# A change to a kernel

A Trainium2 kernel in Tile. Each change is traced through the code before it is run; then its result is given, and at the end why.

## The inputs

From the reference program:

~~~python
kernel_name = 'mk_decoder_preln_d1_seqx_r2_7c1945'
~~~

The reference program's inputs, by name, type and shape:

~~~text
x: float32 [4, 1024, 512]
ctx_768: float32 [4, 1024, 384]
L0_attn_Wa: float32 [512, 16]
L0_attn_ba: float32 [16]
L0_attn_We: float32 [512, 16]
L0_attn_be: float32 [16]
L0_attn_Wi: float32 [512, 512]
L0_attn_Wo: float32 [512, 512]
L0_attn_Wv: float32 [512, 512]
L0_attn_Wout: float32 [512, 512]
L0_attn_chi: float32 [16]
L0_attn_beta_p: float32 [16]
L0_attn_iv_p: float32 [16]
L0_attn_ov_p: float32 [16]
L0_xattn_Wq: float32 [512, 512]
L0_xattn_bq: float32 [512]
L0_xattn_Wk: float32 [384, 512]
L0_xattn_bk: float32 [512]
L0_xattn_Wv: float32 [384, 512]
L0_xattn_bv: float32 [512]
L0_xattn_Wo: float32 [512, 512]
L0_xattn_bo: float32 [512]
L0_ffn_Win: float32 [512, 64]
L0_ffn_bin_: float32 [64]
L0_ffn_W1: float32 [64, 16]
L0_ffn_b1: float32 [64, 16]
L0_ffn_W2: float32 [64, 16]
L0_ffn_b2: float32 [64]
L0_ffn_Wout: float32 [64, 512]
L0_ffn_bout: float32 [512]
~~~

## The kernel

This version passes the check below. Parts that the changes do not touch are left out, as marked.

~~~python
import math
from contextlib import ExitStack
import concourse.bass as bass
import concourse.tile as tile
from concourse import mybir
from concourse.bass import ds, ts
from concourse.masks import make_identity
from concourse._compat import with_exitstack
F32 = mybir.dt.float32
U32 = mybir.dt.uint32
AF = mybir.ActivationFunctionType
ALU = mybir.AluOpType
AX = mybir.AxisListType
P = 128
B, T, D = 4, 1024, 512
H, DH = 16, 32
NPR = H // 2
HG = 4
NT = T // P
NC = D // P
CKV = 384
NCK = CKV // P
HALF = 512
M, INNER = 64, 16
NF = M * INNER // P
VW = DH + 2
# ... lines 27 to 34 left out
def decoder_kernel(ctx: ExitStack, tc: tile.TileContext, a: dict, out: bass.AP):
    nc = tc.nc
    keep = ctx.enter_context(tc.tile_pool(name="keep", bufs=1))
    flag = keep.tile([1, 1], I32, name="flag")
    moderate_path(tc, a, out, flag)
    again = nc.values_load(flag[0:1, 0:1], min_val=0, max_val=1, skip_runtime_bounds_check_because="0 or 1")
    with tc.If(again > 0):
        general_path(tc, a, out)
def moderate_path(tc: tile.TileContext, a: dict, out: bass.AP, flag: bass.AP):
    nc = tc.nc
    x = a["x"]
    with ExitStack() as st:
        enter = st.enter_context
        const = enter(tc.tile_pool(name="mconst", bufs=1))
        dram = enter(tc.tile_pool(name="mdram", bufs=1, space=bass.MemoryType.DRAM))
# ... lines 50 to 72 stand in the diff
            "q0": (a["attn_Wi"], NC), "k0": (a["attn_Wo"], NC), "v0": (a["attn_Wv"], NC),
            "q1": (a["xattn_Wq"], NC), "k1": (a["xattn_Wk"], NCK), "v1": (a["xattn_Wv"], NCK),
            "o1": (a["xattn_Wo"], NC),
        }
        def load_w(which):
            w = wp.tile([P, NC, D], F32, tag="w", name="w")
            if which == "o0":
                nc.sync.dma_start(w, wout_d)
            else:
# ... lines 82 to 95 stand in the diff
            hp = p1.tile([P, 4, NC], F32, name="hp")
            nc.scalar.dma_start(hp, a["headp"])
            sg = p1.tile([P, 3, NC], F32, name="sg")
            nc.scalar.activation(sg, hp[:, 0:3, :], AF.Exp, scale=-1.0)
            nc.vector.tensor_scalar(sg, sg, 1.0, None, ALU.add)
            nc.vector.reciprocal(sg, sg)
            gain = p1.tile([P, NC], F32, name="gain")
            nc.scalar.activation(gain, hp[:, 3, :], AF.Tanh)
            nc.vector.tensor_tensor(gain, gain, sg[:, 1, :], ALU.mult)
            nc.vector.tensor_tensor(gain, gain, sg[:, 2, :], ALU.mult)
            ang = p1.tile([P, 2, NC], F32, name="ang")
            nc.vector.tensor_scalar(ang[:, 0, :], sg[:, 0, :], -1.0, 0.5, ALU.mult, ALU.add)
            nc.vector.tensor_scalar(ang[:, 1, :], sg[:, 0, :], -1.0, 1.0, ALU.mult, ALU.add)
            nc.vector.tensor_tensor(ang[:, 1, :], ang[:, 1, :], sg[:, 0, :], ALU.min)
            cs = p1.tile([P, 2, NC], F32, name="cs")
            nc.scalar.activation(cs, ang, AF.Sin, scale=math.pi)
            for i in range(2):
                nc.vector.tensor_tensor(cs[:, i, :], cs[:, i, :], gain, ALU.mult)
            for c in range(NC):
                rot = p1.tile([P, P], F32, tag="rot", name="rot")
                nc.vector.tensor_scalar(rot, rotj, cs[:, 1, c : c + 1], None, ALU.mult)
                nc.vector.scalar_tensor_tensor(rot, ident, cs[:, 0, c : c + 1], rot, ALU.mult, ALU.add)
                pw = bank()
                nc.tensor.matmul(pw, lhsT=rot, rhs=wraw[:, c, :], start=True, stop=True)
                nc.vector.tensor_copy(wraw[:, c, :], pw)
# ... lines 121 to 167 stand in the diff
            mv = p2.tile([P, n, 2], F32, tag="bnmv", name="bnmv")
            for i in range(n):
                nc.vector.bn_stats(s6[:, i, :], xt[:, i, :])
                nc.vector.bn_aggr(mv[:, i, :], s6[:, i, :])
            return mv, rsqrt(mv, n)
        def rsqrt(mv, n):
            ve = p2.tile([P, n], F32, tag="ve", name="ve")
            nc.vector.tensor_scalar(ve, mv[:, :, 1], EPS, None, ALU.add)
            yi = p2.tile([P, n], I32, tag="yi", name="yi")
            nc.vector.tensor_scalar(yi, ve.bitcast(I32), 1, None, ALU.logical_shift_right)
            nc.vector.tensor_scalar(yi, yi, -1.0, float(MAGIC), ALU.mult, ALU.add)
            y = yi.bitcast(F32)
            w = p2.tile([P, n], F32, tag="nw", name="nw")
            for _ in range(4):
                nc.vector.scalar_tensor_tensor(w, y, -0.5, y, ALU.mult, ALU.mult)
                nc.vector.tensor_tensor(w, w, ve, ALU.mult)
                nc.vector.scalar_tensor_tensor(y, w, 1.5, y, ALU.add, ALU.mult)
            return y
        def normalized(to, xt, mv, rs, i):
            nc.vector.tensor_scalar(to, xt, mv[:, i, 0:1], rs[:, i : i + 1], ALU.subtract, ALU.mult)
        order = [(ph, b) for ph in range(2) for b in range(B)]
# ... lines 189 to 195 stand in the diff
                    nc.sync.dma_start(
                        t[:, 0:NCK, :],
                        a["ctxT"][b].rearrange("(c p) t -> p c t", p=P)[:, :, hf * HALF : (hf + 1) * HALF],
                    )
                    me["ctx", hf] = t
# ... lines 201 to 337 stand in the diff
            steps = []
            late = []
            def scores(g, kt):
                q, k = me["q", hf], me["k"]
                es = []
                for i in range(2):
                    s = ps.tile([P, 2, HALF], F32, tag="s", name="s")
                    for j in range(2):
                        r = slice((2 * i + j) * DH, (2 * i + j + 1) * DH)
                        nc.tensor.matmul(
                            s[:, j, :], lhsT=k[r, g, ts(kt, P)], rhs=q[r, g, :], start=True, stop=True
                        )
                    e = p4.tile([P, 2, HALF], F32, tag="e", name="e")
                    nc.scalar.activation(e, s, AF.Exp, scale=SCALE)
# ... lines 352 to 392 stand in the diff
                    if late:
                        late.pop(0)()
                    late.append(lambda: finish(g, kt, es))
                return f
            def finish(g, kt, es):
                times(g, kt, es)
                if kt == NT - 1:
                    normalize(g)
            for g in range(HG):
                for kt in range(NT):
                    steps.append(step(g, kt))
            steps.append(lambda: late.pop(0)())
            return steps
# ... lines 406 to 417 stand in the diff
                        nc.sync.dma_start(r, x[b][tt * P : (tt + 1) * P, :])
                    else:
                        nc.sync.dma_start(r, x1_d[b][tt])
# ... lines 421 to 455 stand in the diff
                res["xnT"] = p1.tile([P, NC, HALF], F32, tag="fxnT", name="fxnT")
            def tr(t):
                def f():
                    tp = bank()
                    for c in range(NC):
                        nc.tensor.transpose(tp[:, ts(c, P)], res["xn"][:, t, ts(c, P)], ident)
                    nc.vector.tensor_copy(res["xnT"][:, :, ts(t, P)], tp.rearrange("p (c t) -> p c t", c=NC))
                return f
            def inputs():
                ss = bank()
                for c in range(NC):
                    for k in range(2):
                        nc.tensor.matmul(
                            ss[k * M : (k + 1) * M, 0 : 2 * P], lhsT=win[:, c, :],
                            rhs=res["xnT"][:, c, k * 2 * P : (k + 1) * 2 * P],
                            start=(c == 0), stop=(c == NC - 1),
                        )
                sT = p2.tile([P, 2 * P], F32, tag="sT", name="sT", bufs=1)
                nc.vector.tensor_copy(sT, ss[:, 0 : 2 * P])
                res["s"] = sT
                res["g"] = p2.tile([P, 2 * P], F32, tag="g", name="g", bufs=1)
            def hidden(h):
                def f():
                    hid = p2.tile([P, 2 * P], F32, tag="hid", name="hid")
                    nc.scalar.activation(
                        hid, res["s"], AF.Relu, bias=units[:, 1, h : h + 1], scale=units[:, 0, h : h + 1]
                    )
                    if h == 0:
                        nc.vector.tensor_scalar(res["g"], hid, units[:, 2, 0:1], fb[:, 1:2], ALU.mult, ALU.add)
                    else:
                        nc.vector.scalar_tensor_tensor(
                            res["g"], hid, units[:, 2, h : h + 1], res["g"], ALU.mult, ALU.add
                        )
                return f
            def outputs(t):
                def f():
                    po = [bank(), bank()]
                    for k in range(2):
                        nc.tensor.matmul(
                            po[k], lhsT=res["g"][k * M : (k + 1) * M, ts(t, P)], rhs=wout[k * M : (k + 1) * M, :],
                            start=True, stop=True,
                        )
                    for k in range(2):
                        i = 2 * k + t
                        nc.vector.tensor_tensor(res[i], po[k], res[i], ALU.add)
# ... lines 501 to 520 stand in the diff
                f()
                upto = (n + 1) * len(fill) // len(main)
# ... lines 523 to 543 stand in the diff
    nc = tc.nc
    x = a["x"]
    const = ctx.enter_context(tc.tile_pool(name="const", bufs=1))
    dram = ctx.enter_context(tc.tile_pool(name="dram", bufs=1, space=bass.MemoryType.DRAM))
    ps = ctx.enter_context(tc.tile_pool(name="ps", bufs=3, space=bass.MemoryType.PSUM))
    psav = ctx.enter_context(tc.tile_pool(name="psav", bufs=2, space=bass.MemoryType.PSUM))
    def stile():
        return ps.tile([P, 2, HALF], F32, tag="s", name="s")
    x1_d = [[dram.tile([P, 2, D], F32, tag=f"x1_{b}_{t}", name="x1_d") for t in range(NT // 2)] for b in range(B)]
    z_d = [[dram.tile([P, 2, D], F32, tag=f"z_{b}_{t}", name="z_d") for t in range(NT // 2)] for b in range(B)]
    ident = const.tile([P, P], F32, name="ident")
    make_identity(nc, ident)
    nclamp = const.tile([P, 1], F32, name="nclamp")
    nc.gpsimd.memset(nclamp, -CLAMP)
    eps_t = const.tile([P, 1], F32, name="eps_t")
    nc.gpsimd.memset(eps_t, EPS)
    u_d = [dram.tile([1, D], F32, tag=f"u_{b}", name="u_d") for b in range(B)]
    nanmark = const.tile([P, B * NPR], F32, name="nanmark")
    invn = const.tile([P, 1], F32, name="invn")
    nc.gpsimd.memset(invn, 1.0 / T)
    def layernorm(xt, pool, n, to=None):
        to = xt if to is None else to
        st = pool.tile([P, n, 6], F32, tag="bnst", name="bnst")
        mv = pool.tile([P, n, 2], F32, tag="bnmv", name="bnmv")
        for i in range(n):
            nc.vector.bn_stats(st[:, i, :], xt[:, i, :])
            nc.vector.bn_aggr(mv[:, i, :], st[:, i, :])
        rs = pool.tile([P, n], F32, tag="rstd", name="rstd")
        nc.scalar.activation(rs, mv[:, :, 1], AF.Sqrt, bias=eps_t)
        nc.vector.reciprocal(rs, rs)
        for i in range(n):
            nc.vector.tensor_scalar(
                to[:, i, :], xt[:, i, :], mv[:, i, 0:1], rs[:, i : i + 1], ALU.subtract, ALU.mult
            )
    def attention_phases():
        with ExitStack() as st:
            enter = st.enter_context
            wp = enter(tc.tile_pool(name="wp", bufs=1))
            p1 = enter(tc.tile_pool(name="p1", bufs=1))
            p2 = enter(tc.tile_pool(name="p2", bufs=2))
            ep = enter(tc.tile_pool(name="ep", bufs=8))
            def load_w(tag, src, n):
                w = wp.tile([P, NC, D], F32, tag=tag, name=tag)
                nc.sync.dma_start(w[:, 0:n, :], src.rearrange("(c p) f -> p c f", p=P))
                return w
            W = {}
# ... lines 590 to 592 left out
            wae = wp.tile([P, NC, 2 * H], F32, name="wae")
            nc.scalar.dma_start(wae[:, :, 0:H], a["attn_Wa"].rearrange("(c p) h -> p c h", p=P))
            nc.scalar.dma_start(wae[:, :, H:], a["attn_We"].rearrange("(c p) h -> p c h", p=P))
            bae = wp.tile([P, 2 * H], F32, name="bae")
            nc.scalar.dma_start(bae[:, 0:H], a["attn_ba"].partition_broadcast(P))
            nc.scalar.dma_start(bae[:, H:], a["attn_be"].partition_broadcast(P))
            wraw = p1.tile([P, NC, T], F32, tag="AT", name="wraw")
# ... lines 600 to 628 left out
            bqk = wp.tile([2 * DH, 2, NPR], F32, name="bqk")
            nc.scalar.dma_start(bqk, a["bqk"])
            bv_bc = wp.tile([P, D], F32, name="bv_bc")
            nc.scalar.dma_start(bv_bc, a["xattn_bv"].partition_broadcast(P))
            bo_bc = wp.tile([P, D], F32, name="bo_bc")
            nc.scalar.dma_start(bo_bc, a["xattn_bo"].partition_broadcast(P))
            qas, kps = [], []
            for i in range(2):
                qas.append(wp.tile([P, T], F32, tag=f"qa{i}", name="qa"))
                kp = wp.tile([P, 2, T], F32, tag=f"kp{i}", name="kp")
                nc.gpsimd.memset(kp, 0.0)
                for k in range(2):
                    row = (2 + k) * DH
# ... lines 642 to 644 left out
            def x_in(ph, b, hb):
                xt = p1.tile([P, 4, D], F32, tag="xin", name="xin")
# ... lines 647 to 652 left out
            def load_ctx(b):
                cur["ctx_next"] = p1.tile([P, NCK, T], F32, tag="ctxT", name="ctxT")
                nc.sync.dma_start(cur["ctx_next"], a["ctxT"][b].rearrange("(c p) t -> p c t", p=P))
            order = [(ph, b) for ph in range(2) for b in range(B)]
            following = dict(zip(order, order[1:]))
            def first_steps(ph, b, pr):
                steps = []
                me = {"qa": qas[pr % 2], "kp": kps[pr % 2]}
                def ln_half(hb):
                    xt = cur.pop("xin", None)
                    if xt is None:
                        xt = x_in(ph, b, hb)
                    layernorm(xt, p2, 4)
                    if hb == 0:
                        cur["xnT"] = p1.tile([P, NC, T], F32, tag="xnT", name="xnT")
                    me["xt"] = xt
                def ln_transpose(hb, i):
                    tp = stile().rearrange("p a (c t) -> p (a c) t", c=2)
# ... lines 671 to 681 left out
                def project(what):
                    pj = stile()[0 : 2 * DH]
# ... lines 684 to 693 left out
                    pj = pj.rearrange("p a t -> p (a t)")
                    if what == "q":
                        parts = [(me["qa"][0 : 2 * DH, :], slice(0, 2 * DH))]
                        nc.gpsimd.memset(me["qa"][2 * DH :, :], 0.0)
                    else:
                        parts = [(me["kp"][k * DH : k * DH + DH, k, :], slice(k * DH, k * DH + DH)) for k in range(2)]
                    for dst, r in parts:
                        if ph == 0:
                            nc.scalar.copy(dst, pj[r, :])
                        else:
                            bias = bqk[r, 0 if what == "q" else 1, pr : pr + 1]
# ... lines 705 to 726 left out
                def max_rows():
# ... lines 728 to 732 left out
                    tp = stile()[0 : 2 * DH].rearrange("p a t -> p (a t)")
# ... lines 734 to 753 left out
            def values(ph, b, t2):
# ... lines 755 to 758 left out
                pv = stile()
# ... lines 760 to 768 left out
                for k in range(2):
                    t = 2 * t2 + k
                    pvh = pv[:, k, :].rearrange("p (h d) -> p h d", d=DH)
                    if ph == 0:
                        ex = cur["sig"][:, t, H:].unsqueeze(2).to_broadcast([P, H, DH])
# ... lines 774 to 779 left out
                        nc.gpsimd.tensor_copy(v[:, :, :, DH], cur["sig"][:, :, H:])
# ... lines 781 to 785 left out
                        pm = psav.tile([1, H, DH], F32, tag="av", name="pm")
# ... lines 787 to 792 left out
                        pu = psav.tile([P, NC], F32, tag="av", name="pu")
# ... lines 794 to 800 left out
            def gates(b):
                pg = stile()
                for t in range(NT):
                    for c in range(NC):
                        nc.tensor.matmul(
                            pg[:, 0, ts(t, 2 * H)],
                            lhsT=cur["xnT"][:, c, ts(t, P)],
                            rhs=wae[:, c, :],
                            start=(c == 0),
                            stop=(c == NC - 1),
                        )
                sig = p2.tile([P, NT, 2 * H], F32, tag="sig", name="sig")
                bb = bae.unsqueeze(1).to_broadcast([P, NT, 2 * H])
                pgv = pg[:, 0, 0 : NT * 2 * H].rearrange("p (t h) -> p t h", h=2 * H)
                nc.vector.tensor_tensor(sig, pgv, bb, ALU.add)
                nc.scalar.activation(sig, sig, AF.Exp, scale=-1.0)
                nc.vector.tensor_scalar(sig, sig, 1.0, None, ALU.add)
                nc.vector.reciprocal(sig, sig)
                cur["sig"] = sig
            def second_steps(ph, b, pr, me):
# ... lines 821 to 827 left out
                def bounds(hf):
                    bc = p2.tile([P, 2, HALF], F32, tag="bc", name="bc")
                    for k in range(2):
                        row = k * DH
                        nc.gpsimd.partition_broadcast(bc[:, k, :], me["low"][row : row + 1, ts(hf, HALF)])
                    me["bc"] = bc
                def exps(hf, kt):
# ... lines 835 to 846 left out
                    else:
                        if "acc" not in me:
                            me["acc"] = p2.tile([P, 2 * NT], F32, tag="acc", name="acc")
# ... lines 850 to 871 left out
                    av = psav.tile([P, 2, 4, VW], F32, tag="av", name="av")
# ... lines 873 to 884 left out
                    nc.vector.tensor_tensor(mark, me["acc"], me["acc"], ALU.not_equal)
# ... lines 886 to 911 left out
                        res = p2.tile([P, 2, D], F32, tag="res", name="res")
# ... lines 913 to 929 left out
                        res = p2.tile([P, 2, D], F32, tag="res", name="res")
# ... lines 931 to 936 left out
                    po = psav.tile([1, D], F32, tag="av", name="pm")
# ... lines 938 to 980 left out
    def feedforward():
        with ExitStack() as st:
            enter = st.enter_context
            wp = enter(tc.tile_pool(name="fw", bufs=1))
            p2 = enter(tc.tile_pool(name="f2", bufs=2))
            p3 = enter(tc.tile_pool(name="f3", bufs=3))
            win = wp.tile([P, NC, M], F32, name="win")
            nc.scalar.dma_start(win, a["ffn_Win"].rearrange("(c p) m -> p c m", p=P))
            wout = wp.tile([M + 1, D], F32, name="wout")
            nc.scalar.dma_start(wout[0:M, :], a["ffn_Wout"])
            nc.scalar.dma_start(wout[M : M + 1, :], a["ffn_bout"].unsqueeze(0))
            fb = wp.tile([M, 2], F32, name="fb")
            nc.scalar.dma_start(fb, a["ffb"])
            units = wp.tile([P, 3, NF], F32, name="units")
# ... lines 995 to 1006 left out
                gt = wp.tile([M + 1, HALF], F32, tag=f"gt{i}", name="gt")
                nc.gpsimd.memset(gt[M : M + 1, :], 1.0)
                gts.append(gt)
            ones = wp.tile([P, P], F32, name="ones")
            nc.gpsimd.memset(ones, 1.0)
            pn = psav.tile([P, B * NPR], F32, tag="av", name="pn")
# ... lines 1013 to 1021 left out
                xt = p2.tile([P, 4, D], F32, tag="xt", name="xt")
                z = p2.tile([P, 4, D], F32, tag="z", name="z")
                xn = p2.tile([P, 4, D], F32, tag="xn", name="xn")
# ... lines 1025 to 1033 left out
                xnT = p2.tile([P, NC, HALF], F32, tag="xnT", name="xnT")
# ... lines 1035 to 1040 left out
                ss = psav.tile([M, HALF], F32, tag="av", name="ss")
# ... lines 1042 to 1058 left out
                gp = psav.tile([M, HALF], F32, tag="av", name="gp")
# ... lines 1060 to 1111 left out
~~~

## The check

Each version is built for the chip and then run in the instruction-level simulator with its race detector on. The run must end, and the outputs must be finite and agree with the reference within bounds. A version can fail by a data race, a semaphore race, a deadlock, NaN or inf, wrong values, a read of memory that it has not written, or a refusal by the build. The simulator fills memory that was never written with NaN and refuses most reads of bytes that still belong to an earlier tile. Tile gives a tile its slot at its first write; tiles of one tag take their slots in the order in which the code first writes them, while other ready work may be reordered; a deadlock over slots is found when the kernel is built.

## Change 1, to the kernel above

~~~diff
--- before.py
+++ after.py
@@ -50,23 +50,22 @@
         ps = enter(tc.tile_pool(name="mps", bufs=2, space=bass.MemoryType.PSUM))
         pf = enter(tc.tile_pool(name="mpf", bufs=2, space=bass.MemoryType.PSUM))
         pa = enter(tc.tile_pool(name="mpa", bufs=1, space=bass.MemoryType.PSUM))
-        wp = enter(tc.tile_pool(name="mwp", bufs=2))
+        wp = enter(tc.tile_pool(name="mwp", bufs=3))
         p1 = enter(tc.tile_pool(name="mp1", bufs=1))
         p2 = enter(tc.tile_pool(name="mp2", bufs=2))
+        p3 = enter(tc.tile_pool(name="mp3", bufs=3))
         p4 = enter(tc.tile_pool(name="mp4", bufs=4))
         def bank():
             return pf.tile([P, HALF], F32, tag="f", name="f")
         x1_d = [[dram.tile([P, D], F32, tag=f"mx1_{b}_{t}", name="x1_d") for t in range(NT)] for b in range(B)]
         iap_d = [[dram.tile([H, HALF], F32, tag=f"iap_{b}_{i}", name="iap_d") for i in range(2)] for b in range(B)]
+        sum_d = [dram.tile([2, HG, HALF], F32, tag=f"sum_{i}", name="sum_d") for i in range(4)]
+        rec_d = [dram.tile([HG, HALF], F32, tag=f"rec_{i}", name="rec_d") for i in range(4)]
         wout_d = dram.tile([P, NC, D], F32, name="wout_d")
         ident = const.tile([P, P], F32, name="ident")
         make_identity(nc, ident)
-        ones = const.tile([P, DH], F32, name="ones")
+        ones = const.tile([P, 1], F32, name="ones")
         nc.gpsimd.memset(ones, 1.0)
-        blk = const.tile([P, P], F32, name="blk")
-        nc.gpsimd.memset(blk, 0.0)
-        for j in range(HG):
-            nc.gpsimd.memset(blk[j * DH : (j + 1) * DH, j * DH : (j + 1) * DH], 1.0)
         NS = 2 * B * 2 * HG
         marks = const.tile([P, 2 * NS + B * NT], F32, name="marks")
         W_IN = {
@@ -82,14 +81,18 @@
                 src, n = W_IN[which]
                 nc.sync.dma_start(w[:, 0:n, :], src.rearrange("(c p) f -> p c f", p=P))
             return w
+        x0 = p1.tile([P, 4, D], F32, tag="xin", name="xin")
+        nc.sync.dma_start(x0, x[0].rearrange("(t p) d -> p t d", p=P)[:, 0:4, :])
         wae = const.tile([P, NC, 2 * H], F32, name="wae")
         nc.scalar.dma_start(wae[:, :, 0:H], a["attn_Wa"].rearrange("(c p) h -> p c h", p=P))
         nc.scalar.dma_start(wae[:, :, H:], a["attn_We"].rearrange("(c p) h -> p c h", p=P))
-        bae = const.tile([P, 2 * H], F32, name="bae")
-        nc.scalar.dma_start(bae[:, 0:H], a["attn_ba"].partition_broadcast(P))
-        nc.scalar.dma_start(bae[:, H:], a["attn_be"].partition_broadcast(P))
+        nbae = const.tile([P, 1], F32, name="nbae")
+        for t in range(4):
+            for i, k in enumerate(("attn_ba", "attn_be")):
+                nc.scalar.dma_start(nbae[t * 2 * H + i * H : t * 2 * H + (i + 1) * H, :], a[k].unsqueeze(1))
+        nc.vector.tensor_scalar(nbae, nbae, -1.0, None, ALU.mult)
         def rotate_wout():
-            wraw = wp.tile([P, NC, D], F32, tag="w", name="wraw")
+            wraw = wp.tile([P, NC, D], F32, tag="w", name="w")
             nc.scalar.dma_start(wraw, a["attn_Wout"].rearrange("(c p) f -> p c f", p=P))
             rotj = p1.tile([P, P], F32, name="rotj")
             nc.scalar.dma_start(rotj, a["rotj"])
@@ -121,47 +124,47 @@
             nc.sync.dma_start(wout_d, wraw)
         bqk = const.tile([P, 2, NC], F32, name="bqk")
         for k in range(2):
-            nc.scalar.dma_start(
+            nc.gpsimd.dma_start(
                 bqk[k * 2 * DH : (k + 1) * 2 * DH], a["bqk"].rearrange("p w (c k) -> p w c k", k=2)[:, :, :, k]
             )
         def broadcast(name, v):
             t = const.tile([P, D], F32, name=name)
-            nc.scalar.dma_start(t, v.partition_broadcast(P))
+            nc.gpsimd.dma_start(t, v.partition_broadcast(P))
             return t
-        bv_bc = broadcast("bv_bc", a["xattn_bv"])
+        bvT = const.tile([P, NC], F32, name="bvT")
+        nc.gpsimd.dma_start(bvT, a["xattn_bv"].rearrange("(c p) -> p c", p=P))
         bo_bc = broadcast("bo_bc", a["xattn_bo"])
         bout_bc = broadcast("bout_bc", a["ffn_bout"])
+        def fold_bv(wo):
+            pb = bank()
+            for c in range(NC):
+                nc.tensor.matmul(
+                    pb, lhsT=bvT[:, c : c + 1].to_broadcast([P, P]), rhs=wo[:, c, :],
+                    start=(c == 0), stop=(c == NC - 1),
+                )
+            nc.vector.tensor_tensor(bo_bc, pb, bo_bc, ALU.add)
         win = const.tile([P, NC, M], F32, name="win")
-        nc.scalar.dma_start(win, a["ffn_Win"].rearrange("(c p) m -> p c m", p=P))
+        nc.gpsimd.dma_start(win, a["ffn_Win"].rearrange("(c p) m -> p c m", p=P))
         wout = const.tile([P, D], F32, name="wout")
         fb = const.tile([P, 2], F32, name="fb")
         units = const.tile([P, 3, INNER], F32, name="units")
         per = P // INNER
-        for k in range(2):
+        def load_networks(k):
             r = slice(k * M, (k + 1) * M)
-            nc.scalar.dma_start(wout[r, :], a["ffn_Wout"])
-            nc.scalar.dma_start(fb[r, :], a["ffb"])
+            nc.gpsimd.dma_start(wout[r, :], a["ffn_Wout"])
+            nc.gpsimd.dma_start(fb[r, :], a["ffb"])
             for c in range(NF):
                 for w in range(3):
-                    nc.scalar.dma_start(
+                    nc.gpsimd.dma_start(
                         units[k * M + c * per : k * M + (c + 1) * per, w, :],
                         a["units"].rearrange("(m h) w c -> c w m h", h=INNER)[c, w],
                     )
-        nc.vector.scalar_tensor_tensor(
-            units[:, 1, :], units[:, 0, :], fb[:, 0:1], units[:, 1, :], ALU.mult, ALU.add
-        )
-        gts = []
-        one = p1.tile([1, HALF], F32, tag="gs", name="one")
-        nc.gpsimd.memset(one, 1.0)
-        for i in range(2):
-            gt = const.tile([P, HALF], F32, name=f"gt{i}")
-            nc.gpsimd.memset(gt, 0.0)
-            for j in range(HG):
-                row = j * DH + 1
-                nc.scalar.dma_start(gt[row : row + 1, :], one)
-            gts.append(gt)
-        sums = pa.tile([P, HALF], F32, tag="sm", name="sums")
-        nc.vector.memset(sums, 0.0)
+        def fold_bin():
+            nc.vector.scalar_tensor_tensor(
+                units[:, 1, :], units[:, 0, :], fb[:, 0:1], units[:, 1, :], ALU.mult, ALU.add
+            )
+        acc = pa.tile([P, 2, HALF], F32, tag="acc", name="acc")
+        nc.vector.memset(acc, 0.0)
         S = {}
         def stats(xt, n):
             s6 = p2.tile([P, n, 6], F32, tag="bnst", name="bnst")
@@ -189,7 +192,6 @@
         def pre(u):
             ph, b = order[u]
             me = S[u] = {}
-            steps = []
             def load_ctx(hf):
                 def f():
                     t = p2.tile([P, NC, HALF], F32, tag="inT", name="ctxT")
@@ -201,137 +203,124 @@
                 return f
             def ln(hf):
                 def f():
-                    xt = p2.tile([P, 4, D], F32, tag="xin", name="xin", bufs=1)
-                    if ph == 0:
-                        nc.sync.dma_start(xt, x[b].rearrange("(t p) d -> p t d", p=P)[:, 4 * hf : 4 * hf + 4, :])
-                    else:
-                        for t in range(4):
-                            nc.sync.dma_start(xt[:, t, :], x1_d[b][4 * hf + t])
+                    if u == 0 and hf == 0:
+                        xt = x0
+                    else:
+                        xt = p1.tile([P, 4, D], F32, tag="xin", name="xin")
+                        if ph == 0:
+                            nc.sync.dma_start(xt, x[b].rearrange("(t p) d -> p t d", p=P)[:, 4 * hf : 4 * hf + 4, :])
+                        else:
+                            for t in range(4):
+                                nc.sync.dma_start(xt[:, t, :], x1_d[b][4 * hf + t])
                     mv, rs = stats(xt, 4)
                     for t in range(4):
                         normalized(xt[:, t, :], xt[:, t, :], mv, rs, t)
-                    me["xn"] = xt
-                    me["in", hf] = p2.tile([P, NC, HALF], F32, tag="inT", name="xnT")
+                    me["xn", hf] = xt
                 return f
             def tr(hf, t):
                 def f():
+                    if t == 0:
+                        me["in", hf] = p2.tile([P, NC, HALF], F32, tag="inT", name="xnT")
                     tp = bank()
                     for c in range(NC):
-                        nc.tensor.transpose(tp[:, ts(c, P)], me["xn"][:, t, ts(c, P)], ident)
+                        nc.tensor.transpose(tp[:, ts(c, P)], me["xn", hf][:, t, ts(c, P)], ident)
                     nc.vector.tensor_copy(me["in", hf][:, :, ts(t, P)], tp.rearrange("p (c t) -> p c t", c=NC))
                 return f
             def proj(what, g, hf):
-                cell = {}
                 kind = "ctx" if ph == 1 and what == "k" else "in"
                 n = NCK if kind == "ctx" else NC
-                def part(lo, hi):
-                    def f():
-                        if lo == 0:
-                            if g == 0 and (what == "k" and hf == 0 or what == "q" and hf == 0):
-                                me["w" + what] = load_w(f"{what}{ph}")
-                            cell["p"] = bank()
-                        for c in range(lo, hi):
+                def f():
+                    if g == 0 and hf == 0:
+                        me["w" + what] = load_w(f"{what}{ph}")
+                    pj = bank()
+                    for c in range(n):
+                        nc.tensor.matmul(
+                            pj, lhsT=me["w" + what][:, c, ts(g, P)], rhs=me[kind, hf][:, c, :],
+                            start=(c == 0), stop=(c == n - 1),
+                        )
+                    if what == "k":
+                        if g == 0 and hf == 0:
+                            me["k"] = p2.tile([P, NC, T], F32, tag="k", name="k")
+                        dst = me["k"][:, g, ts(hf, HALF)]
+                    else:
+                        if g == 0:
+                            me["q", hf] = p3.tile([P, NC, HALF], F32, tag="q", name="q")
+                        dst = me["q", hf][:, g, :]
+                    if ph == 0:
+                        nc.vector.tensor_copy(dst, pj)
+                    else:
+                        w = 0 if what == "q" else 1
+                        nc.vector.tensor_scalar(dst, pj, bqk[:, w, g : g + 1], None, ALU.add)
+                return f
+            def gates(hf):
+                def f():
+                    pg = bank()
+                    for c in range(NC):
+                        for t in range(4):
                             nc.tensor.matmul(
-                                cell["p"], lhsT=me["w" + what][:, c, ts(g, P)], rhs=me[kind, hf][:, c, :],
-                                start=(c == 0), stop=(c == n - 1),
+                                pg[t * 2 * H : (t + 1) * 2 * H, 0:P], lhsT=wae[:, c, :],
+                                rhs=me["in", hf][:, c, ts(t, P)], start=(c == 0), stop=(c == NC - 1),
                             )
-                        if hi == n:
-                            if what == "k":
-                                if "k" not in me:
-                                    me["k"] = p2.tile([P, NC, T], F32, tag="k", name="k")
-                                dst = me["k"][:, g, ts(hf, HALF)]
-                            else:
-                                if ("q", hf) not in me:
-                                    me["q", hf] = p4.tile([P, NC, HALF], F32, tag="q", name="q")
-                                dst = me["q", hf][:, g, :]
-                            if ph == 0:
-                                nc.vector.tensor_copy(dst, cell["p"])
-                            else:
-                                w = 0 if what == "q" else 1
-                                nc.vector.tensor_scalar(dst, cell["p"], bqk[:, w, g : g + 1], None, ALU.add)
-                    return f
-                return [part(0, 2), part(2, n)]
-            def gates(hf):
-                def f():
-                    pg = bank()
+                    gi = p2.tile([P, P], F32, tag="gi", name="gi")
+                    nc.scalar.activation(gi, pg[:, 0:P], AF.Exp, bias=nbae, scale=-1.0)
+                    nc.vector.tensor_scalar(gi, gi, 1.0, None, ALU.add)
                     for t in range(4):
-                        for c in range(NC):
-                            nc.tensor.matmul(
-                                pg[:, ts(t, 2 * H)], lhsT=me["in", hf][:, c, ts(t, P)], rhs=wae[:, c, :],
-                                start=(c == 0), stop=(c == NC - 1),
-                            )
-                    sig = p2.tile([P, 4, 2 * H], F32, tag="sig", name="sig")
-                    pgv = pg[:, 0 : 4 * 2 * H].rearrange("p (t h) -> p t h", h=2 * H)
-                    nc.vector.tensor_tensor(sig, pgv, bae.unsqueeze(1).to_broadcast([P, 4, 2 * H]), ALU.add)
-                    nc.scalar.activation(sig, sig, AF.Exp, scale=-1.0)
-                    nc.vector.tensor_scalar(sig, sig, 1.0, None, ALU.add)
+                        nc.sync.dma_start(iap_d[b][hf][:, ts(t, P)], gi[t * 2 * H : t * 2 * H + H, :])
+                    me["iap", hf] = p4.tile([P, HG, INNER], F32, tag="iap", name="iap")
+                    nc.sync.dma_start(
+                        me["iap", hf], iap_d[b][hf].rearrange("(g j) (q e) -> (j q) g e", j=HG, e=INNER)
+                    )
+                    me["gi", hf] = gi
+                return f
+            def gates_t(hf):
+                def f():
+                    tp = bank()
+                    nc.tensor.transpose(tp[:, 0:P], me["gi", hf], ident)
                     if hf == 0:
                         me["sw"] = p2.tile([P, NT, H, 2], F32, tag="sw", name="sw")
                         nc.gpsimd.memset(me["sw"][:, :, :, 0:1], 1.0)
-                    nc.vector.reciprocal(me["sw"][:, 4 * hf : 4 * hf + 4, :, 1], sig[:, :, H:])
-                    nc.vector.tensor_scalar(sig[:, :, 0:H], sig[:, :, 0:H], 1e-8, None, ALU.mult)
-                    me["sig"] = sig
-                return f
-            def gates_t(hf):
-                def f():
-                    tp = bank()
-                    for t in range(4):
-                        nc.tensor.transpose(tp[0:H, ts(t, P)], me["sig"][:, t, 0:H], ident)
-                    iap = p1.tile([H, HALF], F32, tag="iap", name="iap")
-                    nc.vector.tensor_copy(iap, tp[0:H, :])
-                    nc.sync.dma_start(iap_d[b][hf], iap)
+                    nc.vector.reciprocal(
+                        me["sw"][:, 4 * hf : 4 * hf + 4, :, 1], tp[:, 0:P].rearrange("p (t h) -> p t h", t=4)[:, :, H:]
+                    )
                 return f
             def values(kt):
-                cell = {}
                 kind = "ctx" if ph == 1 else "in"
                 n = NCK if ph == 1 else NC
-                def part(lo, hi):
-                    def f():
-                        if lo == 0:
-                            if kt == 0:
-                                me["wv"] = load_w(f"v{ph}")
-                                me["v"] = p2.tile([P, NT, H, DH], F32, tag="v", name="v")
-                            cell["p"] = bank()
-                        hf, t = divmod(kt, 4)
-                        for c in range(lo, hi):
-                            nc.tensor.matmul(
-                                cell["p"], lhsT=me[kind, hf][:, c, ts(t, P)], rhs=me["wv"][:, c, :],
-                                start=(c == 0), stop=(c == n - 1),
-                            )
-                        if hi == n:
-                            pv = cell["p"].rearrange("p (h d) -> p h d", d=DH)
-                            if ph == 0:
-                                ex = me["sw"][:, kt, :, 1].unsqueeze(2).to_broadcast([P, H, DH])
-                                nc.vector.tensor_tensor(me["v"][:, kt], pv, ex, ALU.mult)
-                            else:
-                                nc.vector.tensor_tensor(
-                                    me["v"][:, kt], pv, bv_bc.rearrange("p (h d) -> p h d", d=DH), ALU.add
-                                )
-                    return f
-                return [part(0, 2), part(2, n)]
-            if ph == 1:
-                steps += [load_ctx(0), load_ctx(1)]
-                for hf in range(2):
-                    for g in range(HG):
-                        steps += proj("k", g, hf)
-                for kt in range(NT):
-                    steps += values(kt)
-            for hf in range(2):
-                steps.append(ln(hf))
-                for t in range(4):
-                    steps.append(tr(hf, t))
-                if ph == 0:
-                    steps += [gates(hf), gates_t(hf)]
+                def f():
+                    if kt == 0:
+                        me["wv"] = load_w(f"v{ph}")
+                        me["v"] = p2.tile([P, NT, H, DH], F32, tag="v", name="v")
+                    hf, t = divmod(kt, 4)
+                    pv = bank()
+                    for c in range(n):
+                        nc.tensor.matmul(
+                            pv, lhsT=me[kind, hf][:, c, ts(t, P)], rhs=me["wv"][:, c, :],
+                            start=(c == 0), stop=(c == n - 1),
+                        )
+                    pvh = pv.rearrange("p (h d) -> p h d", d=DH)
+                    if ph == 0:
+                        ex = me["sw"][:, kt, :, 1].unsqueeze(2).to_broadcast([P, H, DH])
+                        nc.vector.tensor_tensor(me["v"][:, kt], pvh, ex, ALU.mult)
+                    else:
+                        nc.vector.tensor_copy(me["v"][:, kt], pvh)
+                return f
+            def trs(hf):
+                return [tr(hf, t) for t in range(4)]
+            def projs(what, hf):
+                return [proj(what, g, hf) for g in range(HG)]
+            vs = [values(kt) for kt in range(NT)]
             if ph == 0:
-                for hf in range(2):
-                    for g in range(HG):
-                        steps += proj("k", g, hf)
-                for kt in range(NT):
-                    steps += values(kt)
-            for hf in range(2):
-                for g in range(HG):
-                    steps += proj("q", g, hf)
-            return steps
+                first = trs(0) + [ln(1), gates(0)] + projs("k", 0) + [gates_t(0)] + trs(1) + [gates(1)]
+                return {
+                    "ahead": [ln(0)],
+                    0: first + vs[0:2] + [gates_t(1)] + vs[2:4],
+                    1: projs("k", 1) + vs[4:] + projs("q", 0) + projs("q", 1),
+                }
+            return {
+                "ahead": [load_ctx(0), load_ctx(1)],
+                0: projs("k", 0) + vs[0:4] + projs("k", 1),
+                1: vs[4:] + [ln(0)] + [lambda: None] * 3 + trs(0) + [ln(1)] + projs("q", 0) + trs(1) + projs("q", 1),
+            }
         def attention(u, hf):
             ph, b = order[u]
             me = S[u]
@@ -352,41 +341,49 @@
                     es.append(e)
                 return es
             def times(g, kt, es):
-                if kt == 0:
-                    me["av"] = pa.tile([P, HALF], F32, tag="av", name="av")
-                    me["sm"] = sums
                 for h in range(HG):
                     r = slice(h * DH, (h + 1) * DH)
                     nc.tensor.matmul(
-                        me["av"][r, :], lhsT=me["v"][:, kt, HG * g + h, :], rhs=es[h // 2][:, h % 2, :],
+                        acc[r, 0, :], lhsT=me["v"][:, kt, HG * g + h, :], rhs=es[h // 2][:, h % 2, :],
                         start=(kt == 0), stop=(kt == NT - 1),
                     )
                 for h in range(HG):
-                    r = slice(h * DH, (h + 1) * DH)
-                    w = me["sw"][:, kt, HG * g + h, :] if ph == 0 else ones
-                    if ph == 0:
-                        r = slice(h * DH, h * DH + 2)
+                    n = 2 if ph == 0 else 1
                     nc.tensor.matmul(
-                        me["sm"][r, :], lhsT=w, rhs=es[h // 2][:, h % 2, :],
+                        acc[h * DH : h * DH + n, 1, :],
+                        lhsT=me["sw"][:, kt, HG * g + h, :] if ph == 0 else ones, rhs=es[h // 2][:, h % 2, :],
                         start=(kt == 0), stop=(kt == NT - 1),
                     )
             def normalize(g):
                 i = (u * 2 + hf) * HG + g
+                both = p2.tile([P, 2, HALF], F32, tag="both", name="both")
+                nc.scalar.copy(both, acc)
+                n = 2 if ph == 0 else 1
+                c = p2.tile([P, 2, INNER], F32, tag="c", name="c")
+                for k in range(n):
+                    nc.scalar.dma_start(
+                        sum_d[i % 4][k], both.rearrange("(j r) s q -> j r s q", r=DH)[:, k, 1, :]
+                    )
+                nc.sync.dma_start(
+                    c[:, 0:n, :], sum_d[i % 4][0:n].rearrange("s j (q e) -> (j q) s e", e=INNER)
+                )
+                den = p2.tile([P, INNER], F32, tag="den", name="den")
                 if ph == 0:
-                    gt = gts[i % 2]
-                    for j in range(HG):
-                        nc.sync.dma_start(gt[j * DH : j * DH + 1, :], iap_d[b][hf][HG * g + j : HG * g + j + 1, :])
-                    t = p1.tile([P, HALF], F32, tag="gs", name="gs")
-                    nc.vector.tensor_tensor(t, me["sm"], gt, ALU.mult)
-                    den = bank()
-                    nc.tensor.matmul(den, lhsT=blk, rhs=t, start=True, stop=True)
+                    nc.vector.scalar_tensor_tensor(den, c[:, 0, :], 1e-8, me["iap", hf][:, g, :], ALU.mult, ALU.mult)
+                    nc.vector.tensor_tensor(den, den, c[:, 1, :], ALU.add)
                 else:
-                    den = me["sm"]
-                rec = p2.tile([P, HALF], F32, tag="rec", name="rec", bufs=1)
+                    den = c[:, 0, :]
+                rec = p2.tile([P, INNER], F32, tag="rec", name="rec")
                 nc.vector.reciprocal(rec, den)
-                nc.vector.tensor_tensor(me["q", hf][:, g, :], me["av"], rec, ALU.mult)
                 nc.vector.tensor_reduce(marks[:, i : i + 1], den, AX.X, ALU.add)
                 nc.vector.tensor_reduce(marks[:, NS + i : NS + i + 1], rec, AX.X, ALU.add)
+                nc.sync.dma_start(rec_d[i % 4].rearrange("j (q e) -> (j q) e", e=INNER), rec)
+                all_ = p2.tile([P, HALF], F32, tag="recb", name="recb")
+                for j in range(HG):
+                    nc.sync.dma_start(
+                        all_[j * DH : (j + 1) * DH, :], rec_d[i % 4][j : j + 1, :].to_broadcast([DH, HALF])
+                    )
+                nc.vector.tensor_tensor(me["q", hf][:, g, :], both[:, 0, :], all_, ALU.mult)
             def step(g, kt):
                 def f():
                     es = scores(g, kt)
@@ -406,12 +403,13 @@
         def post(u, hf):
             ph, b = order[u]
             me = S[u]
-            steps = []
             res = {}
             def load(t):
                 def f():
                     if t == 0:
                         me["wo"] = load_w(f"o{ph}")
+                        if (u, hf) == (B, 0):
+                            fold_bv(me["wo"])
                     r = res[t] = p4.tile([P, D], F32, tag="res", name="res", bufs=6)
                     tt = 4 * hf + t
                     if ph == 0:
@@ -421,35 +419,30 @@
                         nc.gpsimd.tensor_tensor(r, r, bo_bc, ALU.add)
                 return f
             def project(t):
-                cell = {}
-                def part(lo, hi):
-                    def f():
-                        if lo == 0:
-                            cell["p"] = bank()
-                        for c in range(lo, hi):
-                            nc.tensor.matmul(
-                                cell["p"], lhsT=me["q", hf][:, c, ts(t, P)], rhs=me["wo"][:, c, :],
-                                start=(c == 0), stop=(c == NC - 1),
-                            )
-                        if hi == NC:
-                            r = res[t]
-                            nc.vector.tensor_tensor(r, cell["p"], r, ALU.add)
-                            if ph == 0:
-                                nc.sync.dma_start(x1_d[b][4 * hf + t], r)
-                            else:
-                                s6 = p2.tile([P, 6], F32, tag="bnst1", name="bnst1")
-                                if t == 0:
-                                    res["mv"] = p2.tile([P, 4, 2], F32, tag="fmv", name="fmv")
-                                nc.vector.bn_stats(s6, r)
-                                nc.vector.bn_aggr(res["mv"][:, t, :], s6)
-                    return f
-                return [part(0, 2), part(2, NC)]
+                def f():
+                    po = bank()
+                    for c in range(NC):
+                        nc.tensor.matmul(
+                            po, lhsT=me["q", hf][:, c, ts(t, P)], rhs=me["wo"][:, c, :],
+                            start=(c == 0), stop=(c == NC - 1),
+                        )
+                    r = res[t]
+                    nc.vector.tensor_tensor(r, po, r, ALU.add)
+                    if ph == 0:
+                        nc.sync.dma_start(x1_d[b][4 * hf + t], r)
+                    else:
+                        s6 = p2.tile([P, 6], F32, tag="bnst1", name="bnst1")
+                        if t == 0:
+                            res["mv"] = p2.tile([P, 4, 2], F32, tag="fmv", name="fmv")
+                        nc.vector.bn_stats(s6, r)
+                        nc.vector.bn_aggr(res["mv"][:, t, :], s6)
+                return f
             def ln():
                 mv = res["mv"]
                 i = 2 * NS + b * NT + 4 * hf
                 nc.gpsimd.tensor_copy(marks[:, i : i + 4], mv[:, :, 1])
                 rs = rsqrt(mv, 4)
-                res["xn"] = p2.tile([P, 4, D], F32, tag="xin", name="xn", bufs=1)
+                res["xn"] = p1.tile([P, 4, D], F32, tag="xin", name="xn")
                 for t in range(4):
                     normalized(res["xn"][:, t, :], res[t], mv, rs, t)
                     nc.gpsimd.tensor_tensor(res[t], res[t], bout_bc, ALU.add)
@@ -501,20 +494,32 @@
                         tt = 4 * hf + i
                         nc.sync.dma_start(out[b][tt * P : (tt + 1) * P, :], res[i])
                 return f
-            for t in range(4):
-                steps.append(load(t))
-            for t in range(4):
-                steps += project(t)
+            loads = [load(t) for t in range(4)]
+            parts = [loads + [project(t) for t in range(4)]]
             if ph == 1:
-                steps.append(ln)
-                for t in range(4):
-                    steps.append(tr(t))
-                steps.append(inputs)
-                for h in range(INNER):
-                    steps.append(hidden(h))
-                for t in range(2):
-                    steps.append(outputs(t))
-            return steps
+                parts[0].append(ln)
+                parts.append([tr(t) for t in range(4)] + [inputs])
+                parts.append([hidden(h) for h in range(INNER)] + [outputs(t) for t in range(2)])
+            return parts
+        def weave(first, second):
+            out, done = [], 0
+            for n, f in enumerate(first):
+                out.append(f)
+                upto = (n + 1) * len(second) // len(first)
+                out += second[done:upto]
+                done = upto
+            return out + second[done:]
+        def fill(parts, more):
+            out = []
+            for n, part in enumerate(parts):
+                if n < 2:
+                    out += part + more[0:4]
+                    more = more[4:]
+                else:
+                    k = max(0, len(more) - 4)
+                    out += weave(part, more[0:k]) + more[k:]
+                    more = []
+            return out + more
         def run(main, fill):
             done = 0
             for n, f in enumerate(main):
@@ -523,21 +528,24 @@
                 for f1 in fill[done:upto]:
                     f1()
                 done = upto
-        rotate_wout()
-        run(pre(0), [])
         n = len(order)
+        first = pre(0)
+        run(first["ahead"] + first[0] + first[1], [])
         for u in range(n):
-            nxt = pre(u + 1) if u + 1 < n else []
-            cut = len(nxt) // 2
-            run(attention(u, 0), (post(u - 1, 1) if u else []) + nxt[:cut])
-            run(attention(u, 1), post(u, 0) + nxt[cut:])
-        run(post(n - 1, 1), [])
+            nxt = pre(u + 1) if u + 1 < n else {"ahead": [], 0: [], 1: []}
+            if u == 0:
+                nxt[0] = [rotate_wout] + nxt[0]
+            if u == B - 1:
+                nxt[0] = [lambda: load_networks(0), lambda: load_networks(1), fold_bin] + nxt[0]
+            run(attention(u, 0), nxt["ahead"] + fill(post(u - 1, 1) if u else [], nxt[0]))
+            run(attention(u, 1), fill(post(u, 0), nxt[1]))
+        run(sum(post(n - 1, 1), []), [])
         fine = p1.tile([P, 2 * NS + B * NT], F32, name="fine")
         nc.vector.tensor_scalar(fine, marks, LIM, None, ALU.is_le)
         least = p1.tile([P, 1], F32, name="least")
         nc.vector.tensor_reduce(least, fine, AX.X, ALU.min)
         pn = bank()
-        nc.tensor.matmul(pn[0:1, 0:1], lhsT=least, rhs=ones[:, 0:1], start=True, stop=True)
+        nc.tensor.matmul(pn[0:1, 0:1], lhsT=least, rhs=ones, start=True, stop=True)
         nc.vector.tensor_scalar(flag, pn[0:1, 0:1], P - 0.5, None, ALU.is_lt)
 @with_exitstack
 def general_path(ctx: ExitStack, tc: tile.TileContext, a: dict, out: bass.AP):
~~~

### Trace

**Step 1, inventory.**
- Pools: `mwp` goes to 3 bufs and pool `mp3` is new. DRAM tiles `sum_d` and `rec_d` are new, four each. `ones` becomes [P,1] and `blk` goes.
- `x0` is loaded early on tag `xin`. `nbae` replaces `bae`. `wraw` stays on tag `w`.
- Constants move to the gpsimd queue. `bvT` and `fold_bv` replace `bv_bc`. `load_networks` and `fold_bin` are deferred. `gts` and `sums` go, and `acc` [P,2,512] in PSUM arrives.
- `pre`: the `inT` tile is created in `tr`. `proj` and `values` are no longer split. Gates are computed transposed. `iap` is on p4 and `q` on p3. The result is a dict.
- `times` and `normalize` use `acc`, `both`, `c`, `den`, `rec` and `recb`, with DRAM round trips.
- `post` returns parts; `weave`, `fill` and the driver are new. The last matmul uses `ones`.

**Step 2, PSUM.** Tag `s` takes 2 × 2 banks, `f` takes 2, and `acc` takes 4096 bytes, or 2. The sum is 8 of 8. `acc[:,0,:]` and `acc[:,1,:]` are separate banks. Each head h writes partitions 32h and up, its own quadrant, so `start=(kt == 0)` clears only that head's bits in that bank. The four groups open together do not meet.

**Step 3, does `nc.scalar.copy(both, acc)` read unwritten PSUM?** Bank 1 gets only rows 32h and 32h+1 from matmuls. `nc.vector.memset(acc, 0.0)` wrote all the other rows, and nothing reallocates `acc`. Group g+1's kt=0 matmul is emitted after the copy and touches the same tile, so Tile orders it. That question closes on the memset.

**Step 4, gates.** For t=3, `pg[96:128, 0:128]` has lhsT [128,32] and rhs [128,128], so M=32 at column tile 96, which is legal. c is the outer loop, but the four groups lie in four quadrants, so interleaving is safe. `nbae` rows 32t+16i are covered by eight DMAs of 16 rows, 128 in all, then negated. exp(-x-b)+1 is the inverse sigmoid. The transpose puts (t h) on the free axis, and `[:, :, H:]` is [P,4,16], matching `sw[:, 4*hf:4*hf+4, :, 1]`. `vs[0:2]` follow `gates_t(0)` and kt 4 to 7 follow `gates_t(1)`, so every `sw` column is written before it is read.

**Step 5, indices of the round trip.** `both` viewed as (j r) with r=32 and index [:, k, 1, :] gives 4 partitions at step 32, start k. The partition step is in dim 0, where the Trainium skill's DMA page requires it. `sum_d` read as (j q): j steps 512, q steps 16 with count 32, and 32·16=512, so they merge into one dim of 128. `iap_d` merges likewise, with g at 2048. So `c`, `iap[:, g, :]` and `den` agree on p=32j+q. For ph 0, den = s0·1e-8·iap + s1, the old formula once `blk` summed both rows. For ph 1, n=1 and only `c[:,0,:]` is read. `rec_d` is written with the same map, and each row j is broadcast to 32 partitions. Head j's output rows in `acc` are 32j..32j+31, a match.

**Step 6, DRAM reuse at i%4.** At i=4 the writes hit `sum_d[0]` from the scalar queue while i=0 read it through sync. Queue order would not protect that; these are Tile DRAM tiles with tracked accesses, so semaphores do. Every wait points backwards.

**Step 7, tag `w`, three slots.** Order: k0, v0, q0, wraw, k1, v1, o(0,0), q1, o(0,1), k2, v2, o(1,0), q2. wraw takes k0's slot; o(0,0) takes wraw's after the store to `wout_d`; q1 takes o(0,0)'s, whose last readers, the projects of `post(0,0)`, come earlier in the same fill; o(0,1) takes k1's, done after `projs("k", 1)`; k2 takes v1's, done after `vs[4:]`; v2 takes q1's. In ph 1 k is finished in part 0 and v before q. No load waits on a later reader.

**Step 8, tag `q`, three slots.** Unit u uses numbers 2u and 2u+1. q(u+1,0) replaces q(u-1,1), read last by `post(u-1,1)` in the previous run. q(u+1,1) replaces q(u,0), whose projects form part 0 of the same fill and come earlier. With the slot free in emission order, no cycle forms.

**Step 9, `xin` and `inT`.** In ph 0: ln(0), trs(0), ln(1), trs(1); each `xin` is read out before the next. Can the post `ln` meet the pre `ln` in ph 1? In `fill(post(u,0), nxt[1])` part 0 ends in the post ln, then `vs[4:]`, then its trs and `inputs`, then `[ln(0)]` and three no-ops. The post tile is dead by then. `nxt[0]` of ph 1 has no ln. For `inT`: ctx0 and ctx1, then in0 at trs(0) after `vs[0:4]` and k0, and in1 after `vs[4:]`. The next load_ctx comes after `projs("q", 1)`. `fxnT`, `g` and `sT` are used up within one post.

**Step 10, other lifetimes.** `iap` has 4 slots for two units of two. `k`, `v` and `sw` have 2, and unit u-1's readers end with `late.pop`. `res` has 6, and each post's stores precede the next post's loads. `po` takes both `f` banks, but every bank is consumed inside its own step.

**Step 11, fold of bv.** lhsT is `bvT[:, c]` with step 0 over 128 columns, so every output row is bv@Wo. Feature order g·128+32h+d equals (c p). Since ph 1 divides by the plain sum, the weights sum to one and the shift is exact. It runs once at (4,0), before the first ph-1 `r + bo_bc`. `load_networks` and `fold_bin` run at u=3, before the first `hidden`.

**Step 12, SBUF bytes per partition, 32-byte rounding.** p1 18304; p2 102464 (`inT` 16384, `k` and `v` 32768 each, `both` 8192, `recb` 4096, rest 8256); p3 24576; p4 29696; `w` 24576; const 9184; `flag` 32. The total is 208832 against about 212,800, leaving about 4,000. Few lines of this path are unprinted.

**Step 13, scheduling functions and marks.** `weave` and `fill` emit every element once, and empty lists work; their local `out` does not reach the closures. All 64 values of i and 32 variance columns are written before `fine`. The sums cover 16 values instead of 512; LIM is not printed. In ph 1 the p2 `den` tile is never written, so it asks for no slot.

**Step 14, weighing.** No fault has been followed to a failure. The riskiest access is the sum round trip through `sum_d[i % 4]`, closed by the matching "(j q)" maps and the tracked DRAM tile. Remaining doubt lies in the margin of about 4,000 bytes and the slot orders. The forecast is that this version passes.

Verdict before the run: it passes the check (chance of passing: 83 in 100).

### Result

The version passed the check. It also gave the right result on a Trainium2 chip.

## Why change 1 passed

A near version deadlocked:

~~~text
DeadlockException: Deadlock detected!
Tile res_2361 (needed by I-2362, InstDMACopy from kernel.py::413) is waiting for a slot of tag 'res' (without tag= or offset=, a tile's tag is its name) of pool 'mp4' (bufs=6); all of that tag's slots are held by res_1471, res_1491, res_1529, res_1549, res_2321, res_2341.
Tile w_1469 (needed by I-1470, InstDMACopy from kernel.py::78) is waiting for a slot of tag 'w' (without tag= or offset=, a tile's tag is its name) of pool 'mwp' (bufs=2); all of that tag's slots are held by w_1310, w_915.
[cut]
~~~

From that version to this one:

~~~diff
--- before.py
+++ after.py
@@ -51,5 +51,5 @@
         pf = enter(tc.tile_pool(name="mpf", bufs=2, space=bass.MemoryType.PSUM))
         pa = enter(tc.tile_pool(name="mpa", bufs=1, space=bass.MemoryType.PSUM))
-        wp = enter(tc.tile_pool(name="mwp", bufs=2))
+        wp = enter(tc.tile_pool(name="mwp", bufs=3))
         p1 = enter(tc.tile_pool(name="mp1", bufs=1))
         p2 = enter(tc.tile_pool(name="mp2", bufs=2))
@@ -60,4 +60,5 @@
         x1_d = [[dram.tile([P, D], F32, tag=f"mx1_{b}_{t}", name="x1_d") for t in range(NT)] for b in range(B)]
         iap_d = [[dram.tile([H, HALF], F32, tag=f"iap_{b}_{i}", name="iap_d") for i in range(2)] for b in range(B)]
+        sum_d = [dram.tile([2, HG, HALF], F32, tag=f"sum_{i}", name="sum_d") for i in range(4)]
         rec_d = [dram.tile([HG, HALF], F32, tag=f"rec_{i}", name="rec_d") for i in range(4)]
         wout_d = dram.tile([P, NC, D], F32, name="wout_d")
@@ -360,9 +361,11 @@
                 n = 2 if ph == 0 else 1
                 c = p2.tile([P, 2, INNER], F32, tag="c", name="c")
-                for j in range(HG):
+                for k in range(n):
                     nc.scalar.dma_start(
-                        c[j * DH : (j + 1) * DH, 0:n, :],
-                        both[j * DH : j * DH + n, 1, :].rearrange("s (q e) -> q s e", e=INNER),
+                        sum_d[i % 4][k], both.rearrange("(j r) s q -> j r s q", r=DH)[:, k, 1, :]
                     )
+                nc.sync.dma_start(
+                    c[:, 0:n, :], sum_d[i % 4][0:n].rearrange("s j (q e) -> (j q) s e", e=INNER)
+                )
                 den = p2.tile([P, INNER], F32, tag="den", name="den")
                 if ph == 0:
~~~

The likeliest place to break is the order of weight tiles under tag `w`. They come as k0, v0, q0, `wraw`, k1, v1, o(0,0), q1. In `run(attention(u, 1), fill(post(u, 0), nxt[1]))`, part 0 loads o(0,0) and projects with it before `projs("k", 1)` and `vs[4:]`, which still read k1 and v1.

With `wp = enter(tc.tile_pool(name="mwp", bufs=3))`, o(0,0) takes the slot of `wraw`, whose last use is the store to `wout_d`. With two slots it must take one held by k1 or v1. Their readers need banks of tag `f` that come after those of the o(0,0) projections, and those projections wait for the load.

The near version's message shows this: `w_1469` waits on tag `w` (bufs=2), whose slots `w_1310` and `w_915` hold. They are likely v1 and k1, with `w_1469` likely o(0,0). `res_2361` waits behind six held `res` tiles; it likely follows from the same stall, since post(0,0) never ends. The version also differs in how `normalize` gathers the sums; the part of the message shown names neither `c` nor `both`. The two edits were not run apart. The rule, a slot at first write and in code order within a tag, is the checker's.

The trace in hindsight. The forecast was right. Step 7 decided it: three slots give o(0,0) the slot of `wraw`, and q1 that of o(0,0) after its last readers. The recount gives the same slots there and in step 8, the 8 banks of step 2, and the 208832 bytes of step 12 with about 4,000 left.



Step 7 did not try two slots, the case that fails. Step 6's claim that every wait points backwards was asserted, not traced. Step 13 left LIM open because it is not printed. The result settles the space margin, the slot orders and the DRAM round trip for this build and these inputs, and the chip run also gave the right result.

To carry over. When work of one unit is woven between weight loads of another, list the tiles of the shared tag in first-write order and check that each new tile's predecessor in its slot has its last reader earlier in emission order, counting the readers that wait for shared PSUM banks.
